# A change to a kernel

A Trainium2 kernel in raw Bass. Each change is traced through the code before it is run; then its result is given, and at the end why.

## The inputs

From the reference program:

~~~python
kernel_name = 'mk_flamingo_gated_d1_seqx_r4_2a80f2'
~~~

The reference program's inputs, by name, type and shape:

~~~text
x: float32 [4, 512, 512]
itok_BxS_13_99985: int32 [4, 512]
ctx_2048: float32 [4, 512, 512]
g_xattn: float32 [1]
g_ffn: float32 [1]
L0_ffn_gate_w: float32 [2048, 512]
L0_ffn_gate_b: float32 [2048]
L0_ffn_val_w: float32 [2048, 512]
L0_ffn_val_b: float32 [2048]
L0_ffn_out_w: float32 [512, 2048]
L0_ffn_out_b: float32 [512]
~~~

## The kernel

This version passes the check below. Parts that the changes do not touch are left out, as marked.

~~~python
import concourse.bass as bass
from concourse import mybir
from contextlib import ExitStack
def gated_block(nc, x, token_ids, ctx_w, g_xattn, g_ffn, gate_w, gate_b, val_w, val_b, out_w, out_b, out):
    f32, f16, bf16 = mybir.dt.float32, mybir.dt.float16, mybir.dt.bfloat16
    i32, u32 = mybir.dt.int32, mybir.dt.uint32
    ALU, ACT, AX = mybir.AluOpType, mybir.ActivationFunctionType, mybir.AxisListType
    P = 128
    B, S, D = x.shape
    N = B * S
    E = ctx_w.shape[0]
    KD = D // P
    H = gate_w.shape[1] // KD
    TILES = N // P
    UNITS = TILES + E - 1
    COLS = N // P
    PER_EXPERT = 25000 // E
    HC = H // D
    G = H // P
    EPS = 1e-5
    MAGIC = 12582912.0
    H_SCALE, W_SCALE, GU_SCALE = 64.0, 256.0, 4.0
    QMAX = 127.0
    CEIL = MAGIC * P
    OFF = 2 * N
    XG, XT, XS = 6, 8, 3
    MEAN, RSTD, TOKEN, ROW = D, D + 1, D + 2, D + 3
    XR = 11
    EARLY = 8
    BOTH = range(EARLY, EARLY + E - 1)
    GAMMA_SLOT = (5, 10, 14)
    PAIRS = 3 * G // 2
    SUMMED = (0, 0, 2, 5, 8, 11, 13, 14, 15, 16, 18, 20, 21, 21, 21, 21, 21, 21, 21)
    ROUNDED = (0, 0, 0, 0, 0, 0, 2, 4, 6, 8, 8, 9, 10, 12, 14, 16, 20, 24, 24, 24, 24)
    SIGNED = (0, 0, 0, 0, 0, 0, 0, 2, 4, 6, 8, 8, 9, 10, 12, 14, 16, 17, 18)
    DVE_SUM = 11
    ACT_SUMS = SUMMED[-1]
    EARLY_SLOT = 15
    WARM = 20
    HOT_POOL = 8
    COPIED = (1, 2, 4, 3, 5, 6)
    PIECES = E * KD // 2
    LOW_DVE = (E - 1) * KD // 2
    x_rows = x.rearrange("b s d -> (b s) d")
    out_rows = out.rearrange("b s d -> (b s) d")
    tok_v = token_ids.rearrange("b (q c) -> (b q) c", c=COLS)
    x1_low = nc.dram_tensor("x1_low", (EARLY * P, ROW), f32, kind="Internal").ap()
    x1_high = nc.dram_tensor("x1_high", (N - EARLY * P, ROW), f32, kind="Internal").ap()
    ctx = ExitStack()
    with ctx:
        def sb(name, shape, dt):
            return ctx.enter_context(nc.sbuf_tensor(name, shape, dt))
        def sem(name):
            return ctx.enter_context(nc.semaphore(name))
# ... lines 55 to 58 left out
        w_hi, w_lo = (w_both[:, i * E * KD * D // 2:(i + 1) * E * KD * D // 2].bitcast(f16).rearrange("p (n d) -> p n d", d=D)
                      for i in range(2))
# ... lines 61 to 65 left out
        guT_hi, guT_lo = turned[:, 2, :], turned[:, 3, :]
# ... lines 67 to 117 left out
        def areas_of(region):
            at = 0
            def area(n, dt=f32):
                nonlocal at
                v = region[:, at:at + n]
                at += n
                assert at <= region.shape[1]
                return v if dt == f32 else v.bitcast(dt)
            return area
        area = areas_of(raw_flat[:, 0:2 * G * D])
        xq = area(D)
        xi = area(D // 2, bf16)
        xiT = area(D, bf16).rearrange("p (b k m) -> p b k m", b=2, m=P)
        sc = area(16 * TILES).rearrange("p (t k) -> p t k", k=16)
        x1_in = area(XR * ROW).rearrange("p (b d) -> p b d", b=XR)
        x_frees = 6
        bias_g, bias_v, bias_o = area(H), area(H), area(D)
        g_sb = area(2 * 2 * D).rearrange("p (b d) -> p b d", b=2)
        v_sb = area(2 * 2 * D).rearrange("p (b d) -> p b d", b=2)
        y_out = xg[:, 4:6, :]
        area = areas_of(w_both[:, :])
        z = area(2 * H).rearrange("p (b d) -> p b d", b=2)
        zq = area(H)
        zi = area(H // 2, bf16)
        ziT = xg[:, 0:4, :].rearrange("p a b -> p (a b)").bitcast(bf16).rearrange("p (b h m) -> p b h m", b=2, m=P)
        banks = ctx.enter_context(nc.psum_tensor("banks", [P, 8, D], f32))
        bank = [banks[:, i, :] for i in range(8)]
        hT_ps, a_ps, guT_ps, y_ps = bank[0:4]
        small = bank[6]
        prefix_ps = small[:, 0:(COLS + 1) * E]
        perm_ps = small[:, 128:128 + UNITS]
        gam_ps = bank[7]
        def a_of(j):
            return bank[7] if isinstance(j, int) and j == 1 else a_ps
        def hT_of(j):
            return hTs[isinstance(j, int) and j == 1]
        w_pair = [banks[:, 4:6, :], banks[:, 2:4, :], banks[:, 6:8, :], banks[:, 4:6, :],
# ... lines 155 to 157 left out
        def o_of(t):
            return {TILES - 3: bank[5], TILES - 2: bank[2], TILES - 1: bank[3]}.get(t, o_ps)
# ... lines 160 to 163 left out
        mask_made, prefix_done, hot_made, perm_done = sem("mask_made"), sem("prefix_done"), sem("hot_made"), sem("perm_done")
        places_read, rows_named, hot_pool = sem("places_read"), sem("rows_named"), sem("hot_pool")
# ... lines 166 to 177 left out
        h_made, hT_done, hThi_made, hTlo_made = sem("h_made"), sem("hT_done"), sem("hThi_made"), sem("hTlo_made")
        a_done, silu_made, gu_made = sem("a_done"), sem("silu_made"), sem("gu_made")
        guT_done, guThi_made, guTlo_made = sem("guT_done"), sem("guThi_made"), sem("guTlo_made")
        y_done, x1_made = sem("y_done"), sem("x1_made")
# ... lines 182 to 184 left out
        x1_loaded = [sem(f"x1_loaded{n}") for n in range(XT)]
        xn_made, x_step, xs_made, xq_made, xi_made, x_turned = (
            sem("xn_made"), sem("x_step"), sem("xs_made"), sem("xq_made"), sem("xi_made"), sem("x_turned"))
        g_done, v_done, g_made, v_made, s_made, z_made, z_last = (
            sem("g_done"), sem("v_done"), sem("g_made"), sem("v_made"), sem("s_made"), sem("z_made"), sem("z_last"))
        zmax_made, z_step, zs_made, zq_made, zi_made, z_turned, z_read = (
            sem("zmax_made"), sem("z_step"), sem("zs_made"), *([sem(f"{name}{half}") for half in range(2)] for name in (
                "zq_made", "zi_made", "z_turned", "z_read")))
        xs2_made, zs2_made, outgam_made, bias_scaled = sem("xs2_made"), sem("zs2_made"), sem("outgam_made"), sem("bias_scaled")
        shift_step, shifts = sem("shift_step"), sem("shifts")
        o_done, o_made, biased, stored = sem("o_done"), sem("o_made"), sem("biased"), [sem("stored0"), sem("stored1")]
        block = ctx.enter_context(nc.Block())
        def flat(ap):
            return ap.rearrange("p a b -> p (a b)")
        @block.sync
        def _(sp):
            sp.dma_start(tok[:, :], tok_v).then_inc(tok_loaded, 16)
            for e in range(E):
                sp.dma_start(flat(raw[:, 2 * G + KD * e:2 * G + KD * (e + 1), :]), ctx_w[e, :, :]).then_inc(ctx_loaded[e], 16)
# ... lines 204 to 217 left out
            def stored_units(count):
                for n in range(XS):
                    sp.wait_ge(scattered[n], 16 * ((count + XS - 1 - n) // XS))
            def load_rows(t):
                if t >= XR:
                    sp.wait_ge(stored[(t - XR) % 2], 16 * ((t - XR) // 2 + 1))
                rows = x1_low[t * P:(t + 1) * P, :] if t < EARLY else x1_high[(t - EARLY) * P:(t - EARLY + 1) * P, :]
                sp.dma_start(x1_in[:, t % XR, :], rows).then_inc(x1_loaded[t % XT], 16)
            def turn_x(t):
                sp.wait_ge(xi_made, t + 1)
                if t >= 2:
                    sp.wait_ge(v_done, 2 * (t - 1))
                sp.dma_start_transpose(xiT[:, t % 2, :, :], xi).then_inc(x_turned, 16)
            def turn_z(t, half):
                sp.wait_ge(zi_made[half], t + 1)
                if t == 0:
                    sp.wait_ge(x1_made, UNITS)
                if t >= 2:
                    sp.wait_ge(z_read[half], t - 1)
                sp.dma_start_transpose(ziT[:, t % 2, half * G // 2:(half + 1) * G // 2, :],
                                       zi[:, half * H // 2:(half + 1) * H // 2]).then_inc(z_turned[half], 16)
            sp.wait_ge(signed, x_frees)
            stored_units(EARLY)
            sp.wait_ge(low_scattered, 16 * len(BOTH))
            for t in range(EARLY):
                load_rows(t)
            sp.wait_ge(signed, G)
            sp.dma_start(bias_g, gate_b.partition_broadcast(P)).then_inc(bias_loaded, 16)
            sp.dma_start(bias_v, val_b.partition_broadcast(P)).then_inc(bias_loaded, 16)
            sp.dma_start(bias_o, out_b.partition_broadcast(P)).then_inc(bias_loaded, 16)
            turn_x(0)
            turn_x(1)
            stored_units(UNITS)
            for t in range(EARLY, XR):
                load_rows(t)
            for t in range(TILES):
                if t >= 1:
                    turn_z(t - 1, 0)
                    turn_z(t - 1, 1)
                if t + 2 < TILES:
                    turn_x(t + 2)
                if t >= 4 and t + 7 < TILES:
                    load_rows(t + 7)
            turn_z(TILES - 1, 1)
            turn_z(TILES - 1, 0)
            for n in range(2):
                sp.wait_ge(stored[n], 16 * TILES // 2)
        @block.gpsimd
        def _(pool):
            nc.gpsimd.memset(one[:, :], 1.0).then_inc(consts32, 1)
            nc.gpsimd.memset(mask[:, COLS, :], 0.0).then_inc(consts16, 1)
            nc.gpsimd.memset(ones16[:, :], 1.0).then_inc(consts16, 1)
            nc.gpsimd.memset(before16[:, :], 1.0).then_inc(consts_made, 1)
# ... lines 271 to 277 left out
            for ap, pattern, first, step in ((iota_unit, [[P, UNITS]], 0, 0), (iota_id, [[1, COLS]], 1, COLS),
                                             (iota_place, [[P, UNITS]], 0, 1), (iota_col, [[1, P]], 0, 0)):
                nc.gpsimd.iota(ap, pattern=pattern, base=first, channel_multiplier=step,
                               allow_small_or_imprecise_dtypes=True).then_inc(consts32, 1)
            for ap, value in ((halves[:, 0, :], -0.5), (halves[:, 1, :], EPS),
                              (magic[:, 0:1], MAGIC), (magic[:, 1:2], -MAGIC), (ones32[:, :], 1.0)):
# ... lines 284 to 286 left out
            def gather(j):
                if j >= XG:
                    pool.wait_ge(x1_made, j - XG + 1)
                nc.gpsimd.indirect_dma_start(
                    out=xg[:, j % XG, :], out_offset=None, in_=x_rows,
                    in_offset=bass.IndirectOffsetOnAxis(ap=gather_at[:, j:j + 1], axis=0)).then_inc(gathered[j % XG], 16)
            def scatter_to(j, rows, high, scattered_to):
                nc.gpsimd.indirect_dma_start(
                    out=rows, out_offset=bass.IndirectOffsetOnAxis(ap=scatter_at[:, high, j:j + 1], axis=0),
                    in_=x1_sb[:, j % XS, :], in_offset=None, bounds_check=rows.shape[0] - 1, oob_is_err=False,
                ).then_inc(scattered_to, 16)
# ... lines 298 to 311 left out
            def rstd_of(var, to, eps, minus_half, eps_const, made):
                nc.gpsimd.tensor_tensor(eps, var, eps_const, ALU.add).then_inc(eps_added, 1)
                eps_adds[0] += 1
                pool.wait_ge(eps_added, eps_adds[0])
                nc.gpsimd.tensor_tensor(to, eps, minus_half, ALU.pow).then_inc(made, 1)
            def unit_rstd(j):
                pool.wait_ge(unit_aggr, j + 1)
                if j >= 2:
                    pool.wait_ge(h_made, j - 1)
                n = j % 2
                rstd_of(mean_var[:, n, 1:2], rstd[:, n:n + 1], var_eps[:, 0, n:n + 1], halves[:, 0, 0:1], halves[:, 1, 0:1], rstd_made)
            rstds = [0]
            def tile_rstd(t):
                pool.wait_ge(x1_loaded[t % XT], 16 * (t // XT + 1))
                of = x1_in[:, t % XR, RSTD:RSTD + 1]
                rstd_of(of, of, var_eps[:, 1, 0:1], halves[:, 0, 0:1], halves[:, 1, 0:1], tile_rstds)
                rstds[0] += 1
                pool.wait_ge(tile_rstds, rstds[0])
                mean = x1_in[:, t % XR, MEAN:MEAN + 1]
                nc.gpsimd.tensor_scalar(mean, mean, of, -1.0, ALU.mult, ALU.mult).then_inc(shifts, 1)
            def first_rstds(count):
                for t in range(count):
                    pool.wait_ge(x1_loaded[t % XT], 16 * (t // XT + 1))
                of, mean = x1_in[:, 0:count, RSTD], x1_in[:, 0:count, MEAN]
                rstd_of(of, of, var_eps[:, 1, 0:count], halves[:, 0, 0:count], halves[:, 1, 0:count], tile_rstds)
                rstds[0] += 1
                pool.wait_ge(tile_rstds, rstds[0])
                nc.gpsimd.tensor_tensor(mean, mean, of, ALU.mult).then_inc(shift_step, 1)
                pool.wait_ge(shift_step, 1)
                nc.gpsimd.tensor_scalar(mean, mean, one[:, 0:1], -1.0, ALU.mult, ALU.mult).then_inc(shifts, count)
            def w_low(p):
                pool.wait_ge(w_scaled, p - LOW_DVE + 1)
                nc.gpsimd.tensor_tensor(flat(w_lo[:, 2 * p:2 * p + 2, :]), flat(raw[:, 2 * G + 2 * p:2 * G + 2 * p + 2, :]),
                                        flat(w_hi[:, 2 * p:2 * p + 2, :]), ALU.subtract).then_inc(wlo_pool, 1)
            def name(j):
                if j >= XS:
                    pool.wait_ge(scattered[j % XS], 16 * (j // XS))
                if j - XS in BOTH:
                    pool.wait_ge(low_scattered, 16 * (j - XS - EARLY + 1))
                nc.gpsimd.tensor_copy(x1_sb[:, j % XS, TOKEN:ROW].bitcast(u32), gather_at[:, j:j + 1]).then_inc(named, 1)
            def round_pair(p):
                m = p // (G // 2)
                if p % (G // 2) == 0:
                    pool.wait_ge(gam_made, m + 1)
                    for q in range(4):
                        pool.wait_ge(raw_loaded[4 * m + q], 16)
                w = flat(raw[:, 2 * p:2 * p + 2, :])
                nc.gpsimd.tensor_scalar(w, w, inv_gam[:, m:m + 1], magic[:, 0:1], ALU.mult, ALU.add).then_inc(rounded, 1)
            def z_pair(t, c, width=2 * D):
                pool.wait_ge(s_made, 2 * t + c + 1)
                pool.wait_ge(v_made, 2 * t + c + 1)
                nc.gpsimd.tensor_tensor(z[:, t % 2, 2 * D * c:2 * D * c + width], g_sb[:, c, 0:width],
                                        v_sb[:, c, 0:width], ALU.mult).then_inc(z_made, 1)
            pool.wait_ge(consts32, 10)
            pool.wait_ge(rows_named, 1)
            for c in range(HOT_POOL):
                nc.gpsimd.tensor_scalar(row_hot[:, c, :], iota_col, row_f[:, c:c + 1], None, ALU.is_equal).then_inc(hot_pool, 1)
            pool.wait_ge(gather_ready, 1)
            for j in range(3):
                gather(j)
            unit_rstd(0)
            gather(3)
            unit_rstd(1)
            unit_rstd(2)
            for j in range(UNITS + 2):
# ... lines 377 to 380 left out
                if j == UNITS + 1:
                    pool.wait_ge(y_done, UNITS)
                    z_pair(0, 0)
                if j + 4 < UNITS:
# ... lines 385 to 400 left out
            def unshift_z(t):
                pool.wait_ge(zq_made[1], t + 1)
                if t >= 1:
                    pool.wait_ge(z_turned[1], 16 * t)
                nc.gpsimd.tensor_scalar(zi[:, H // 2:H], zq[:, H // 2:H], magic[:, 1:2], one[:, 0:1],
                                        ALU.add, ALU.mult).then_inc(zi_made[1], 1)
            def add_bias(t):
                pool.wait_ge(xn_made, t + 1)
                v = x1_in[:, t % XR, 0:D]
                nc.gpsimd.tensor_tensor(v, v, bias_o, ALU.add).then_inc(biased, 1)
            def store(t):
                pool.wait_ge(o_made, t + 1)
                row_at = x1_in[:, t % XR, TOKEN:ROW].bitcast(u32)
                nc.gpsimd.indirect_dma_start(
                    out=out_rows, out_offset=bass.IndirectOffsetOnAxis(ap=row_at, axis=0),
                    in_=y_out[:, t % 2, :], in_offset=None).then_inc(stored[t % 2], 16)
            for t in range(TILES):
                if t >= 2:
# ... lines 419 to 436 left out
        def _(pe):
            pe.wait_ge(consts16, 3)
            pe.wait_ge(mask_made, 1)
            mask_flat = flat(mask[:, :, :])
            nc.tensor.matmul(prefix_ps, before16[:, :], mask_flat, start=True, stop=False)
            for s in range(1, COLS + 1):
                last = nc.tensor.matmul(prefix_ps[:, s * E:], ones16[:, :], mask_flat[:, 0:(COLS + 1 - s) * E],
                                        start=False, stop=(s == COLS))
            last.then_inc(prefix_done, 1)
            pe.wait_ge(unit_hot_made, 1)
            for c in range(COLS):
                if c < HOT_POOL:
                    pe.wait_ge(hot_pool, c + 1)
                else:
                    pe.wait_ge(hot_made, c - HOT_POOL + 1)
                last = nc.tensor.matmul(perm_ps, row_hot[:, c, :], unit_hot[:, 1, c, :],
                                        start=(c == 0), stop=(c == COLS - 1))
            last.then_inc(perm_done, 1)
            pe.wait_ge(whi_made, 1)
            for i in range(WARM):
                nc.tensor.matmul(a_ps, w_hi[:, 0, 0:P], w_hi[:, 1, :], start=True, stop=True)
            def turn_h(j):
                pe.wait_ge(h_made, j + 1)
                for k in range(KD):
                    last = nc.tensor.transpose(hT_ps[:, k * P:(k + 1) * P], h_sb[:, k * P:(k + 1) * P], ident32[:, :])
                last.then_inc(hT_done, 1)
            def expert_of(j):
                return pe.value_load(expert_row[0:1, bass.ds(j, 1)], min_val=0, max_val=(E - 1) * KD)
            def product(acc, hi, lo, e4, experts=None, between=None):
                if experts is not None:
                    pe.wait_ge(whi_made, experts * KD // 2)
                for i, (a, w) in enumerate(((hi, w_hi), (lo, w_hi), (hi, w_lo))):
                    if i == 2 and experts is not None:
                        pe.wait_ge(wlo_made, min(experts * KD // 2, LOW_DVE))
                        if experts == E:
                            pe.wait_ge(wlo_pool, PIECES - LOW_DVE)
                    if i == 1 and between is not None:
                        between()
                    for k in range(KD):
                        last = nc.tensor.matmul(acc[:, :], a[:, k * P:(k + 1) * P], flat(w[:, bass.ds(e4 + k, 1), :]),
                                                start=(k == 0 and i == 0), stop=(k == KD - 1 and i == 2))
                return last
            def turn_gu(j):
                pe.wait_ge(gu_made, j + 1)
                for k in range(KD):
                    last = nc.tensor.transpose(guT_ps[:, k * P:(k + 1) * P], gu_sb[:, k * P:(k + 1) * P], ident32[:, :])
                last.then_inc(guT_done, 1)
            def sum_gamma(m):
                pe.wait_ge(abs_summed, min(G // 2 * (m + 1), ACT_SUMS))
                if m == 2:
                    pe.wait_ge(abs_summed_dve, PAIRS - ACT_SUMS)
                pe.wait_ge(consts32, 10)
                if m:
                    pe.wait_ge(gam_made, m)
                of = slice(G // 2 * m, G // 2 * (m + 1))
                nc.tensor.matmul(gam_ps[:, of], ones32[:, :], abs_sum[:, of], start=True, stop=True).then_inc(gam_done, 1)
            def slot(j, before=True, unit=True, after=True, gamma=None, between=None):
                first = isinstance(j, int) and j == 1
                if first:
                    pe.wait_ge(wlo_made, 3)
                if before and not first:
                    turn_gu(j - 1)
                if unit:
                    e4 = expert_of(j)
                    pe.wait_ge(hTlo_made, j + 1)
                    product(a_of(j), *hT_of(j), e4, j + 1 if isinstance(j, int) and j < E else None, between).then_inc(a_done, 1)
                if gamma is not None:
                    sum_gamma(gamma)
                if first:
                    turn_gu(j - 1)
                if after:
                    turn_h(j + 1)
                if before:
                    e4 = expert_of(j - 1)
                    pe.wait_ge(guTlo_made, j)
                    if not (isinstance(j, int) and j == 1):
                        pe.wait_ge(x1_made, j - 1)
                    product(y_ps, guT_hi, guT_lo, e4).then_inc(y_done, 1)
            turn_h(0)
            pe.wait_ge(experts_ready, 1)
            def turn_second():
                pe.wait_ge(hTlo_made, 1)
                turn_h(1)
            slot(0, before=False, after=False, between=turn_second)
            for j in range(1, GAMMA_SLOT[2] + 1):
                slot(j, gamma=GAMMA_SLOT.index(j) if j in GAMMA_SLOT else None)
            with pe.Fori(GAMMA_SLOT[2] + 1, UNITS - 1) as j:
                slot(j)
            slot(UNITS - 1, after=False)
            def gate(t, n, c, pair, start=False):
                if not start:
                    pe.wait_ge(v_made, n - 1)
                for b in range(2):
                    for k in range(KD):
                        last = nc.tensor.matmul(ring[pair][:, b, :], flat(xiT[:, bass.ds(t % 2, 1), k, :]),
                                                tern[:, k * HC + 2 * c + b, :], start=(k == 0), stop=(k == KD - 1))
                last.then_inc(g_done, 1)
            def val(t, n, c, pair, start=False):
                if not start:
                    pe.wait_ge(g_made, n)
                for b in range(2):
                    for k in range(KD):
                        last = nc.tensor.matmul(ring[pair][:, b, :], flat(xiT[:, bass.ds(t % 2, 1), k, :]),
                                                tern[:, G + k * HC + 2 * c + b, :], start=(k == 0), stop=(k == KD - 1))
                last.then_inc(v_done, 1)
            def down(t, half, start=False, to=o_ps, order=(0, 1)):
                pe.wait_ge(z_turned[half], 16 * (t + 1))
                if half == order[0] and to is o_ps:
                    if start:
                        pe.wait_ge(signed, PAIRS)
                    else:
                        pe.wait_ge(o_made, t)
                for k in range(half * G // 2, (half + 1) * G // 2):
                    last = nc.tensor.matmul(to, flat(ziT[:, bass.ds(t % 2, 1), k, :]), tern[:, 2 * G + k, :],
                                            start=(k == order[0] * G // 2), stop=(k == (order[1] + 1) * G // 2 - 1))
                last.then_inc(z_read[half], 1)
            def ffn_slot(t, third, downs=True, start_down=False):
                pe.wait_ge(x_turned, 16 * (t + 1))
                gate(t, 2 * t, 0, third)
                val(t, 2 * t, 0, (third + 1) % 3)
                if downs:
                    down(t - 3, 0, start_down)
                gate(t, 2 * t + 1, 1, (third + 2) % 3)
                val(t, 2 * t + 1, 1, third)
                if downs:
                    down(t - 3, 1)
            turn_gu(UNITS - 1)
            pe.wait_ge(x_turned, 16)
            pe.wait_ge(signed, G)
            gate(0, 0, 0, 0, start=True)
            val(0, 0, 0, 1, start=True)
            e4 = expert_of(UNITS - 1)
            pe.wait_ge(guTlo_made, UNITS)
            pe.wait_ge(x1_made, UNITS - 1)
            product(y_ps, guT_hi, guT_lo, e4).then_inc(y_done, 1)
            pe.wait_ge(g_made, 1)
            gate(0, 1, 1, 0, start=True)
            pe.wait_ge(v_made, 1)
            val(0, 1, 1, 1, start=True)
            pe.wait_ge(x1_made, UNITS)
            ffn_slot(1, 2, downs=False)
            ffn_slot(2, 0, downs=False)
            ffn_slot(3, 1, start_down=True)
            with pe.Fori(0, 3) as r:
# ... lines 581 to 596 left out
        def _(act):
            act.wait_ge(consts32, 1)
            nc.scalar.activation(tanh_g[:, 0:1], one[:, :], ACT.Silu).then_inc(silu_first, 1)
            def w_high(p):
                if p % 2 == 0:
                    act.wait_ge(ctx_loaded[p // 2], 16)
                nc.scalar.activation(flat(w_hi[:, 2 * p:2 * p + 2, :]), flat(raw[:, 2 * G + 2 * p:2 * G + 2 * p + 2, :]),
                                     ACT.Copy, scale=W_SCALE).then_inc(whi_made, 1)
            def w_copy(p):
                if p == 2:
                    act.wait_ge(places_read, 1)
                elif p == 5:
                    act.wait_ge(gu_made, 2)
                elif p == 3 or p == 4:
                    act.wait_ge(wlo_made, 1 if p == 3 else 4)
                nc.scalar.activation(flat(w_pair[p]), flat(raw[:, 2 * G + 2 * p:2 * G + 2 * p + 2, :]),
                                     ACT.Copy, scale=W_SCALE).then_inc(w_copied, 1)
            def w_scale(p):
                act.wait_ge(whi_made, p + 1)
                w = flat(raw[:, 2 * G + 2 * p:2 * G + 2 * p + 2, :])
                nc.scalar.activation(w, w, ACT.Copy, scale=W_SCALE).then_inc(w_scaled, 1)
# ... lines 618 to 629 left out
            def h_hi(j):
                act.wait_ge(hT_done, j + 1)
                nc.scalar.activation(hT_of(j)[0], hT_ps[:, :], ACT.Copy, scale=H_SCALE).then_inc(hThi_made, 1)
            def silu(j):
                act.wait_ge(a_done, j + 1)
                nc.scalar.activation(gu_sb[:, :], a_of(j)[:, :], ACT.Silu, scale=1 / (H_SCALE * W_SCALE)).then_inc(silu_made, 1)
            def gu_hi(j):
                act.wait_ge(guT_done, j + 1)
                nc.scalar.activation(guT_hi, guT_ps[:, :], ACT.Copy, scale=GU_SCALE).then_inc(guThi_made, 1)
            def sum_abs(p):
                act.wait_ge(raw_loaded[p // 2], 16)
                if p:
                    act.wait_ge(abs_summed, p)
                if p == G:
                    act.wait_ge(high_ready, 1)
                nc.scalar.activation(flat(tern[:, 2 * p:2 * p + 2, :]), flat(raw[:, 2 * p:2 * p + 2, :]), ACT.Abs,
                                     accum_out=abs_sum[:, p:p + 1]).then_inc(abs_summed, 1)
            def sign_pair(p):
                act.wait_ge(rounded, p + 1)
                nc.scalar.activation(flat(tern[:, bass.ds(2 * p, 2), :]), flat(raw[:, bass.ds(2 * p, 2), :]), ACT.Sign,
                                     bias=magic[:, 1:2]).then_inc(signed, 1)
# ... lines 651 to 655 left out
            def slot(j):
# ... lines 657 to 682 left out
                for p in signs[first_sign:]:
                    sign_pair(p)
            def x_round(t):
                act.wait_ge(xs_made, t + 1)
                if not (isinstance(t, int) and t == 0):
                    act.wait_ge(xi_made, t)
                nc.scalar.activation(xq, xn, ACT.Identity, scale=flat(sc[:, bass.ds(t, 1), 2:3]),
                                     bias=magic[:, 0:1]).then_inc(xq_made, 1)
            def x_unshift(t):
                act.wait_ge(xq_made, t + 1)
                if not (isinstance(t, int) and t == 0):
                    act.wait_ge(x_turned, 16 * t)
                nc.scalar.activation(xi, xq, ACT.Identity, bias=magic[:, 1:2]).then_inc(xi_made, 1)
            def z_round(t, half, start=False):
                act.wait_ge(zs_made, t + 1)
                if not start:
                    act.wait_ge(zi_made[half], t)
                a, b = half * H // 2, (half + 1) * H // 2
                nc.scalar.activation(zq[:, a:b], flat(z[:, bass.ds(t % 2, 1), a:b]), ACT.Identity,
                                     scale=flat(sc[:, bass.ds(t, 1), 12:13]), bias=magic[:, 0:1]).then_inc(zq_made[half], 1)
            def norm(t):
                act.wait_ge(shifts, t + 1)
                if not (isinstance(t, int) and t == 0):
                    act.wait_ge(xq_made, t)
                of = flat(x1_in[:, bass.ds(t % XR, 1), :])
                nc.scalar.activation(xn, of[:, 0:D], ACT.Identity, scale=of[:, RSTD:RSTD + 1],
                                     bias=of[:, MEAN:MEAN + 1]).then_inc(xn_made, 1)
            def unshift_z(t, start=False):
                act.wait_ge(zq_made[0], t + 1)
                if not start:
                    act.wait_ge(z_turned[0], 16 * t)
                nc.scalar.activation(zi[:, 0:H // 2], zq[:, 0:H // 2], ACT.Identity, bias=magic[:, 1:2]).then_inc(zi_made[0], 1)
            def silu_gate(t, c):
                act.wait_ge(g_made, 2 * t + c + 1)
                nc.scalar.activation(g_sb[:, c, :], g_sb[:, c, :], ACT.Silu).then_inc(s_made, 1)
            def ffn_slot(t, before=True, start=False, after=True, ahead=True, last=False):
                silu_gate(t, 0)
                if start:
                    for p in range(PAIRS - 3, PAIRS):
                        sign_pair(p)
                if before:
                    z_round(t - 1, 0, start)
                    if last:
                        silu_gate(t, 1)
                    unshift_z(t - 1, start)
                    z_round(t - 1, 1, start)
                if not last:
                    silu_gate(t, 1)
                if after:
                    x_round(t + 2)
                    x_unshift(t + 2)
                if ahead:
                    norm(t + 3)
            for j in range(UNITS):
                slot(j)
            gu_hi(UNITS - 1)
            silu_gate(0, 0)
            x_round(2)
            x_unshift(2)
            norm(3)
            silu_gate(0, 1)
            for p in range(SIGNED[-1], PAIRS - 3):
                sign_pair(p)
            act.wait_ge(y_done, UNITS)
            ffn_slot(1, start=True)
            with act.Fori(2, TILES - 3) as t:
                ffn_slot(t)
            ffn_slot(TILES - 3, ahead=False)
            ffn_slot(TILES - 2, after=False, ahead=False)
            ffn_slot(TILES - 1, after=False, ahead=False, last=True)
            z_round(TILES - 1, 0)
        @block.vector
        def _(dve):
            steps = [0]
            def then(ins):
                steps[0] += 1
                ins.then_inc(route_step, 1)
                dve.wait_ge(route_step, steps[0])
# ... lines 761 to 767 left out
            for k in range(1, E - 1):
                v.tensor_tensor(mask[:, 0:COLS, k], ge[:, k - 1, :], ge[:, k, :], ALU.subtract)
            v.tensor_copy(mask[:, 0:COLS, E - 1], ge[:, E - 2, :]).then_inc(mask_made, 1)
            v.memset(base[:, 0:1], 0.0)
            dve.wait_ge(prefix_done, 1)
# ... lines 773 to 780 left out
            then(v.tensor_scalar(unit_a, slot_f, -(P - 1) / 2, CEIL, ALU.add, ALU.add))
            then(v.tensor_scalar(unit_f, unit_a, -CEIL, None, ALU.add))
            v.tensor_tensor(row_f, slot_f, unit_f, ALU.subtract).then_inc(rows_named, 1)
            dve.wait_ge(consts32, 10)
            then(v.tensor_tensor(unit_hot[:, 0, :, :], iota_unit.unsqueeze(1).broadcast_to([P, COLS, UNITS]),
                                 unit_f.unsqueeze(2).broadcast_to([P, COLS, UNITS]), ALU.is_equal))
            v.tensor_tensor(unit_hot[:, 1, :, :], unit_hot[:, 0, :, :],
                            iota_id.unsqueeze(2).broadcast_to([P, COLS, UNITS]), ALU.mult).then_inc(unit_hot_made, 1)
            dve.wait_ge(rows_named, 1)
            for c in range(HOT_POOL, COLS):
                v.tensor_scalar(row_hot[:, c, :], iota_col, row_f[:, c:c + 1], None, ALU.is_equal).then_inc(hot_made, 1)
            dve.wait_ge(perm_done, 1)
            v.tensor_scalar(gather_at[:, :], perm_ps, -1.0, 0.0, ALU.add, ALU.max).then_inc(gather_ready, 1)
            then(v.tensor_scalar(exp_f[:, 0, :], iota_unit, base[:, 1:2], None, ALU.is_ge))
            for k in range(2, E):
                then(v.scalar_tensor_tensor(exp_f[:, k - 1, :], iota_unit, base[:, k:k + 1],
                                            exp_f[:, k - 2, :], ALU.is_ge, ALU.add))
            v.tensor_scalar(expert_row[:, :], exp_f[0:1, E - 2, :], float(KD), None, ALU.mult).then_inc(experts_ready, 1)
            def w_low(p):
                dve.wait_ge(whi_made, p + 1)
                dve.wait_ge(w_copied, COPIED[p])
                v.scalar_tensor_tensor(flat(w_lo[:, 2 * p:2 * p + 2, :]), flat(w_pair[p]), 1.0,
                                       flat(w_hi[:, 2 * p:2 * p + 2, :]), ALU.mult, ALU.subtract).then_inc(wlo_made, 1)
            def unit_rows(j):
                return flat(xg[:, bass.ds(j % XG, 1), :])
            def norm(j):
                dve.wait_ge(rstd_made, j + 1)
                n = j % 2
                v.tensor_scalar(h_sb[:, :], unit_rows(j), mean_var[:, n, 0:1], rstd[:, n:n + 1],
                                ALU.subtract, ALU.mult).then_inc(h_made, 1)
            def unit_stats(j):
                dve.wait_ge(gathered[j % XG], j // XG * 16 + 16)
                if j:
                    dve.wait_ge(unit_aggr, j)
                v.bn_stats(bn6[:, 0, :], unit_rows(j)).then_inc(unit_bn, 1)
                dve.wait_ge(unit_bn, j + 1)
                if j >= 2:
                    dve.wait_ge(h_made, j - 1)
                v.bn_aggr(mean_var[:, j % 2, :], bn6[:, 0, :]).then_inc(unit_aggr, 1)
            def h_low(j):
                dve.wait_ge(hThi_made, j + 1)
                v.scalar_tensor_tensor(hT_of(j)[1], hT_ps[:, :], H_SCALE, hT_of(j)[0], ALU.mult, ALU.subtract).then_inc(hTlo_made, 1)
            def gu(j):
                dve.wait_ge(silu_made, j + 1)
                v.scalar_tensor_tensor(gu_sb[:, :], a_of(j)[:, :], 1 / (H_SCALE * W_SCALE), gu_sb[:, :],
                                       ALU.mult, ALU.mult).then_inc(gu_made, 1)
            def gu_low(j):
                dve.wait_ge(guThi_made, j + 1)
                v.scalar_tensor_tensor(guT_lo, guT_ps[:, :], GU_SCALE, guT_hi, ALU.mult, ALU.subtract).then_inc(guTlo_made, 1)
            def x1(j):
                dve.wait_ge(y_done, j + 1)
                if j >= XS:
                    dve.wait_ge(scattered[j % XS], 16 * (j // XS))
                if j - XS in BOTH:
                    dve.wait_ge(low_scattered, 16 * (j - XS - EARLY + 1))
                v.scalar_tensor_tensor(x1_sb[:, j % XS, 0:D], y_ps[:, :], y_scale[:, 0:1], xg[:, j % XG, :],
                                       ALU.mult, ALU.add).then_inc(x1_made, 1)
            def x1_bn_stats(j):
                dve.wait_ge(x1_made, j + 1)
                v.bn_stats(bn6[:, 1, :], x1_sb[:, j % XS, 0:D]).then_inc(x1_bn, 1)
            def x1_aggr(j):
                dve.wait_ge(x1_bn, j + 1)
                v.bn_aggr(x1_sb[:, j % XS, MEAN:MEAN + 2], bn6[:, 1, :]).then_inc(x1_stats, 1)
            def gamma(m):
                dve.wait_ge(gam_done, m + 1)
                v.tensor_reduce(gam_sum[:, m:m + 1], gam_ps[:, G // 2 * m:G // 2 * (m + 1)], AX.X, ALU.add).then_inc(gam_step, 1)
                dve.wait_ge(gam_step, 2 * m + 1)
                v.tensor_scalar(gam[:, m:m + 1], gam_sum[:, m:m + 1], 1 / (H * D), 1e-5, ALU.mult, ALU.max).then_inc(gam_step, 1)
                dve.wait_ge(gam_step, 2 * m + 2)
                v.reciprocal(inv_gam[:, m:m + 1], gam[:, m:m + 1]).then_inc(gam_made, 1)
            def padding_before():
                then(v.tensor_tensor(padding, ceiled, prefix_ps[:, COLS * E:(COLS + 1) * E], ALU.subtract))
                for k in range(1, E):
                    v.tensor_scalar(shift[:, k - 1, :], iota_unit, base[:, k:k + 1], padding[:, k - 1:k], ALU.is_ge, ALU.mult)
                then(v.tensor_scalar(absent, perm_ps, 0.5, float(OFF), ALU.is_lt, ALU.mult))
                v.tensor_tensor(place_of, iota_place, absent, ALU.add).then_inc(places_read, 1)
            def scatter_places():
                dve.wait_ge(places_read, 1)
                for k in range(1, E - 1):
                    then(v.tensor_tensor(place_of, place_of, shift[:, k - 1, :], ALU.subtract))
                then(v.tensor_tensor(place_of, place_of, shift[:, E - 2, :], ALU.subtract))
                v.tensor_scalar(scatter_at[:, 0, :], place_of, 0.0, None, ALU.add).then_inc(scatter_ready, 1)
            def high_places():
                then(v.tensor_scalar(absent, place_of, float(EARLY * P), float(OFF), ALU.is_lt, ALU.mult))
                v.scalar_tensor_tensor(scatter_at[:, 1, :], place_of, -float(EARLY * P), absent,
                                       ALU.add, ALU.add).then_inc(high_ready, 1)
            def sum_abs(p):
                dve.wait_ge(raw_loaded[p // 2], 16)
                v.tensor_reduce(abs_sum[:, p:p + 1], flat(raw[:, 2 * p:2 * p + 2, :]), AX.X, ALU.add,
                                apply_absolute_value=True).then_inc(abs_summed_dve, 1)
            w_low(0)
            w_low(1)
# ... lines 873 to 883 left out
            dve.wait_ge(tanh_made, 1)
            v.tensor_scalar(y_scale[:, :], tanh_g[:, 0:1], 1 / (GU_SCALE * W_SCALE), None, ALU.mult).then_inc(yscale_made, 1)
            dve.wait_ge(yscale_made, 1)
            def col(t, k):
                return sc[:, t, k:k + 1]
            def x_max(t):
                dve.wait_ge(xn_made, t + 1)
                v.tensor_reduce(col(t, 0), xn, AX.X, ALU.max, apply_absolute_value=True).then_inc(x_step, 1)
            def x_gamma(t):
                dve.wait_ge(x_step, 2 * t + 1)
                v.tensor_scalar(col(t, 1), col(t, 0), 1e-5, 1 / QMAX, ALU.max, ALU.mult).then_inc(x_step, 1)
            def x_scales(t):
                dve.wait_ge(x_step, 2 * t + 2)
                v.reciprocal(col(t, 2), col(t, 1)).then_inc(xs_made, 1)
                v.tensor_scalar(col(t, 3), gam[:, 0:1], col(t, 1), None, ALU.mult).then_inc(xs2_made, 1)
                v.tensor_scalar(col(t, 4), gam[:, 1:2], col(t, 1), None, ALU.mult).then_inc(xs2_made, 1)
            def pre_gate(t, c):
                n = 2 * t + c
                if c == 0:
                    dve.wait_ge(xs2_made, 2 * (t + 1))
                dve.wait_ge(g_done, n + 1)
                if n >= 2:
                    dve.wait_ge(z_made, n - 1)
                v.scalar_tensor_tensor(g_sb[:, c, :], flat(ring[(4 * t + 2 * c + 1) % 3 if t else 0]), col(t, 3), bias_g[:, 2 * c * D:2 * (c + 1) * D],
                                       ALU.mult, ALU.add).then_inc(g_made, 1)
            def pre_val(t, c):
                n = 2 * t + c
                dve.wait_ge(v_done, n + 1)
                if n >= 2:
                    dve.wait_ge(z_made, n - 1)
                v.scalar_tensor_tensor(v_sb[:, c, :], flat(ring[(4 * t + 2 * c + 2) % 3 if t else 1]), col(t, 4), bias_v[:, 2 * c * D:2 * (c + 1) * D],
                                       ALU.mult, ALU.add).then_inc(v_made, 1)
            def z_max(t, c):
                dve.wait_ge(z_made, 2 * t + c + 1)
                v.tensor_reduce(col(t, 5 + c), z[:, t % 2, 2 * D * c:2 * D * (c + 1)], AX.X, ALU.max,
                                apply_absolute_value=True).then_inc(zmax_made, 1)
            def z_max_both(t):
                dve.wait_ge(zmax_made, 2 * t + 2)
                v.tensor_scalar(col(t, 9), col(t, 5), col(t, 6), 1e-5, ALU.max, ALU.max).then_inc(z_step, 1)
            def z_gamma(t):
                dve.wait_ge(z_step, 2 * t + 1)
                v.tensor_scalar(col(t, 11), col(t, 9), 1 / QMAX, None, ALU.mult).then_inc(z_step, 1)
            def z_scales(t):
                dve.wait_ge(z_step, 2 * t + 2)
                v.reciprocal(col(t, 12), col(t, 11)).then_inc(zs_made, 1)
                v.tensor_scalar(col(t, 13), col(t, 11), out_gam[:, 0:1], None, ALU.mult).then_inc(zs2_made, 1)
            def finish(t):
                dve.wait_ge(z_read[0 if t == TILES - 1 else 1], t + 1)
                dve.wait_ge(biased, t + 1)
                dve.wait_ge(zs2_made, t + 1)
                if t == 0:
                    dve.wait_ge(x1_made, UNITS)
                if t >= 2:
                    dve.wait_ge(stored[t % 2], 16 * (t // 2))
                v.scalar_tensor_tensor(y_out[:, t % 2, :], o_of(t), col(t, 13), x1_in[:, t % XR, 0:D],
                                       ALU.mult, ALU.add).then_inc(o_made, 1)
            for j in range(UNITS):
# ... lines 941 to 968 left out
                if j == UNITS - 1:
                    dve.wait_ge(bias_loaded, 48)
                    v.tensor_tensor(out_gam[:, :], gam[:, 2:3], tanh_g[:, 1:2], ALU.mult).then_inc(outgam_made, 1)
                    v.tensor_scalar(bias_o, bias_o, tanh_g[:, 1:2], None, ALU.mult).then_inc(bias_scaled, 1)
                if j >= 1:
                    x1(j - 1)
# ... lines 975 to 1014 left out
            dve.wait_ge(v_made, 2 * TILES)
            v.tensor_tensor(z[:, t % 2, H - D:H], g_sb[:, 1, last], v_sb[:, 1, last], ALU.mult).then_inc(z_last, 1)
            z_max(t, 0)
            dve.wait_ge(z_last, 1)
            z_max(t, 1)
            z_max_both(t)
            z_gamma(t)
            z_scales(t)
            half = slice(H // 2, H)
            dve.wait_ge(zs_made, TILES)
            dve.wait_ge(zi_made[1], t)
            v.tensor_scalar(zq[:, half], z[:, t % 2, half], col(t, 12), MAGIC, ALU.mult, ALU.add).then_inc(zq_made[1], 1)
            for half in (1, 0):
                dve.wait_ge(zq_made[half], TILES)
                dve.wait_ge(z_turned[half], 16 * t)
                v.tensor_scalar(zi[:, half * H // 2:(half + 1) * H // 2], zq[:, half * H // 2:(half + 1) * H // 2],
                                -MAGIC, None, ALU.add).then_inc(zi_made[half], 1)
            for t in range(TILES - 4, TILES):
                finish(t)
_INS = ["x", "itok_BxS_13_99985", "ctx_2048", "g_xattn", "g_ffn", "L0_ffn_gate_w", "L0_ffn_gate_b",
        "L0_ffn_val_w", "L0_ffn_val_b", "L0_ffn_out_w", "L0_ffn_out_b"]
def kernel(**inputs):
    import numpy as np
    import concourse.bacc as bacc
    from concourse.bass_utils import run_bass_kernel_spmd as run
    nc = bacc.Bacc("TRN2", target_bir_lowering=False, num_devices=1)
    arrays, args = {}, []
    for name in _INS:
# ... lines 1043 to 1050 left out
        args.append(nc.dram_tensor(f"in_{name}", a.shape, mybir.dt.from_np(a.dtype), kind="ExternalInput").ap())
    out = nc.dram_tensor("out_0", inputs["x"].shape, mybir.dt.float32, kind="ExternalOutput").ap()
# ... lines 1053 to 1055 left out
~~~

## The check

Each version is built for the chip and then run in the instruction-level simulator with its race detector on. The run must end, and the outputs must be finite and agree with the reference within bounds. A version can fail by a data race, a semaphore race, a deadlock, NaN or inf, wrong values, a read of memory that it has not written, or a refusal by the build. The simulator fills memory that was never written with NaN and refuses most reads of bytes that still belong to an earlier tile. The race detector takes semaphore waits and drains, with what follows from them, as order. Queue order serves between TensorE's matmuls and transposes, except in the row-tile case below; on another engine it does not order a compute instruction's write after an earlier compute instruction's read, whatever the distance. It also counts as data races, when nothing orders them, two engines on one PSUM bank and 32-partition quadrant, reads included; two matmuls from different row tiles of one tiling mode into one bank and quadrant; and two Pool instructions in which different Q7 cores both read or both write the same 16 partitions, the cores being counted from each operand's start partition. A wait on an engine's compute instruction covers its earlier compute instructions. Most reads of SBUF or PSUM bytes last written under another tensor's name are refused, padding included.

## Change 1, to the kernel above

~~~diff
--- before.py
+++ after.py
@@ -37,7 +37,7 @@
     ACT_SUMS = SUMMED[-1]
     EARLY_SLOT = 15
     WARM = 20
-    HOT_POOL = 8
+    HOT_DVE = 13
     COPIED = (1, 2, 4, 3, 5, 6)
     PIECES = E * KD // 2
     LOW_DVE = (E - 1) * KD // 2
@@ -129,12 +129,13 @@
         xi = area(D // 2, bf16)
         xiT = area(D, bf16).rearrange("p (b k m) -> p b k m", b=2, m=P)
         sc = area(16 * TILES).rearrange("p (t k) -> p t k", k=16)
-        x1_in = area(XR * ROW).rearrange("p (b d) -> p b d", b=XR)
+        x1_in = area(-(-XR * ROW // 8) * 8)[:, 0:XR * ROW].rearrange("p (b d) -> p b d", b=XR)
         x_frees = 6
         bias_g, bias_v, bias_o = area(H), area(H), area(D)
         g_sb = area(2 * 2 * D).rearrange("p (b d) -> p b d", b=2)
         v_sb = area(2 * 2 * D).rearrange("p (b d) -> p b d", b=2)
         y_out = xg[:, 4:6, :]
+        zi_last = g_sb[:, 0, :].bitcast(bf16)
         area = areas_of(w_both[:, :])
         z = area(2 * H).rearrange("p (b d) -> p b d", b=2)
         zq = area(H)
@@ -191,6 +192,7 @@
             sem("zmax_made"), sem("z_step"), sem("zs_made"), *([sem(f"{name}{half}") for half in range(2)] for name in (
                 "zq_made", "zi_made", "z_turned", "z_read")))
         xs2_made, zs2_made, outgam_made, bias_scaled = sem("xs2_made"), sem("zs2_made"), sem("outgam_made"), sem("bias_scaled")
+        z_turned_last = [sem(f"z_turned_last{half}") for half in range(2)]
         shift_step, shifts = sem("shift_step"), sem("shifts")
         o_done, o_made, biased, stored = sem("o_done"), sem("o_made"), sem("biased"), [sem("stored0"), sem("stored1")]
         block = ctx.enter_context(nc.Block())
@@ -234,8 +236,10 @@
                     sp.wait_ge(x1_made, UNITS)
                 if t >= 2:
                     sp.wait_ge(z_read[half], t - 1)
+                last = t == TILES - 1
+                of = zi_last if last else zi
                 sp.dma_start_transpose(ziT[:, t % 2, half * G // 2:(half + 1) * G // 2, :],
-                                       zi[:, half * H // 2:(half + 1) * H // 2]).then_inc(z_turned[half], 16)
+                                       of[:, half * H // 2:(half + 1) * H // 2]).then_inc((z_turned_last if last else z_turned)[half], 16)
             sp.wait_ge(signed, x_frees)
             stored_units(EARLY)
             sp.wait_ge(low_scattered, 16 * len(BOTH))
@@ -247,14 +251,17 @@
             sp.dma_start(bias_o, out_b.partition_broadcast(P)).then_inc(bias_loaded, 16)
             turn_x(0)
             turn_x(1)
+            turn_x(2)
             stored_units(UNITS)
             for t in range(EARLY, XR):
                 load_rows(t)
             for t in range(TILES):
+                if t == 1:
+                    turn_x(t + 2)
                 if t >= 1:
                     turn_z(t - 1, 0)
                     turn_z(t - 1, 1)
-                if t + 2 < TILES:
+                if 1 < t < TILES - 2:
                     turn_x(t + 2)
                 if t >= 4 and t + 7 < TILES:
                     load_rows(t + 7)
@@ -364,7 +371,7 @@
                                         v_sb[:, c, 0:width], ALU.mult).then_inc(z_made, 1)
             pool.wait_ge(consts32, 10)
             pool.wait_ge(rows_named, 1)
-            for c in range(HOT_POOL):
+            for c in range(HOT_DVE, COLS):
                 nc.gpsimd.tensor_scalar(row_hot[:, c, :], iota_col, row_f[:, c:c + 1], None, ALU.is_equal).then_inc(hot_pool, 1)
             pool.wait_ge(gather_ready, 1)
             for j in range(3):
@@ -445,10 +452,10 @@
             last.then_inc(prefix_done, 1)
             pe.wait_ge(unit_hot_made, 1)
             for c in range(COLS):
-                if c < HOT_POOL:
-                    pe.wait_ge(hot_pool, c + 1)
+                if c < HOT_DVE:
+                    pe.wait_ge(hot_made, c + 1)
                 else:
-                    pe.wait_ge(hot_made, c - HOT_POOL + 1)
+                    pe.wait_ge(hot_pool, c - HOT_DVE + 1)
                 last = nc.tensor.matmul(perm_ps, row_hot[:, c, :], unit_hot[:, 1, c, :],
                                         start=(c == 0), stop=(c == COLS - 1))
             last.then_inc(perm_done, 1)
@@ -462,16 +469,21 @@
                 last.then_inc(hT_done, 1)
             def expert_of(j):
                 return pe.value_load(expert_row[0:1, bass.ds(j, 1)], min_val=0, max_val=(E - 1) * KD)
-            def product(acc, hi, lo, e4, experts=None, between=None):
+            def product(acc, hi, lo, e4, low_made, experts=None, between=None):
                 if experts is not None:
                     pe.wait_ge(whi_made, experts * KD // 2)
-                for i, (a, w) in enumerate(((hi, w_hi), (lo, w_hi), (hi, w_lo))):
-                    if i == 2 and experts is not None:
+                passes = [(hi, w_hi), (hi, w_lo), (lo, w_hi)]
+                if experts is not None and experts > 1:
+                    passes[1:] = passes[:0:-1]
+                for i, (a, w) in enumerate(passes):
+                    if i == 2 and between is not None:
+                        between()
+                    if w is w_lo and experts is not None:
                         pe.wait_ge(wlo_made, min(experts * KD // 2, LOW_DVE))
                         if experts == E:
                             pe.wait_ge(wlo_pool, PIECES - LOW_DVE)
-                    if i == 1 and between is not None:
-                        between()
+                    if a is lo:
+                        pe.wait_ge(*low_made)
                     for k in range(KD):
                         last = nc.tensor.matmul(acc[:, :], a[:, k * P:(k + 1) * P], flat(w[:, bass.ds(e4 + k, 1), :]),
                                                 start=(k == 0 and i == 0), stop=(k == KD - 1 and i == 2))
@@ -498,8 +510,9 @@
                     turn_gu(j - 1)
                 if unit:
                     e4 = expert_of(j)
-                    pe.wait_ge(hTlo_made, j + 1)
-                    product(a_of(j), *hT_of(j), e4, j + 1 if isinstance(j, int) and j < E else None, between).then_inc(a_done, 1)
+                    pe.wait_ge(hThi_made, j + 1)
+                    product(a_of(j), *hT_of(j), e4, (hTlo_made, j + 1),
+                            j + 1 if isinstance(j, int) and j < E else None, between).then_inc(a_done, 1)
                 if gamma is not None:
                     sum_gamma(gamma)
                 if first:
@@ -508,10 +521,10 @@
                     turn_h(j + 1)
                 if before:
                     e4 = expert_of(j - 1)
-                    pe.wait_ge(guTlo_made, j)
+                    pe.wait_ge(guThi_made, j)
                     if not (isinstance(j, int) and j == 1):
                         pe.wait_ge(x1_made, j - 1)
-                    product(y_ps, guT_hi, guT_lo, e4).then_inc(y_done, 1)
+                    product(y_ps, guT_hi, guT_lo, e4, (guTlo_made, j)).then_inc(y_done, 1)
             turn_h(0)
             pe.wait_ge(experts_ready, 1)
             def turn_second():
@@ -540,7 +553,10 @@
                                                 tern[:, G + k * HC + 2 * c + b, :], start=(k == 0), stop=(k == KD - 1))
                 last.then_inc(v_done, 1)
             def down(t, half, start=False, to=o_ps, order=(0, 1)):
-                pe.wait_ge(z_turned[half], 16 * (t + 1))
+                if order == (1, 0):
+                    pe.wait_ge(z_turned_last[half], 16)
+                else:
+                    pe.wait_ge(z_turned[half], 16 * (t + 1))
                 if half == order[0] and to is o_ps:
                     if start:
                         pe.wait_ge(signed, PAIRS)
@@ -566,9 +582,9 @@
             gate(0, 0, 0, 0, start=True)
             val(0, 0, 0, 1, start=True)
             e4 = expert_of(UNITS - 1)
-            pe.wait_ge(guTlo_made, UNITS)
+            pe.wait_ge(guThi_made, UNITS)
             pe.wait_ge(x1_made, UNITS - 1)
-            product(y_ps, guT_hi, guT_lo, e4).then_inc(y_done, 1)
+            product(y_ps, guT_hi, guT_lo, e4, (guTlo_made, UNITS)).then_inc(y_done, 1)
             pe.wait_ge(g_made, 1)
             gate(0, 1, 1, 0, start=True)
             pe.wait_ge(v_made, 1)
@@ -718,6 +734,9 @@
             def ffn_slot(t, before=True, start=False, after=True, ahead=True, last=False):
                 silu_gate(t, 0)
                 if start:
+                    x_round(t + 2)
+                    x_unshift(t + 2)
+                    norm(t + 3)
                     for p in range(PAIRS - 3, PAIRS):
                         sign_pair(p)
                 if before:
@@ -744,7 +763,7 @@
             for p in range(SIGNED[-1], PAIRS - 3):
                 sign_pair(p)
             act.wait_ge(y_done, UNITS)
-            ffn_slot(1, start=True)
+            ffn_slot(1, start=True, after=False, ahead=False)
             with act.Fori(2, TILES - 3) as t:
                 ffn_slot(t)
             ffn_slot(TILES - 3, ahead=False)
@@ -787,7 +806,7 @@
             v.tensor_tensor(unit_hot[:, 1, :, :], unit_hot[:, 0, :, :],
                             iota_id.unsqueeze(2).broadcast_to([P, COLS, UNITS]), ALU.mult).then_inc(unit_hot_made, 1)
             dve.wait_ge(rows_named, 1)
-            for c in range(HOT_POOL, COLS):
+            for c in range(HOT_DVE):
                 v.tensor_scalar(row_hot[:, c, :], iota_col, row_f[:, c:c + 1], None, ALU.is_equal).then_inc(hot_made, 1)
             dve.wait_ge(perm_done, 1)
             v.tensor_scalar(gather_at[:, :], perm_ps, -1.0, 0.0, ALU.add, ALU.max).then_inc(gather_ready, 1)
@@ -1024,10 +1043,10 @@
             dve.wait_ge(zs_made, TILES)
             dve.wait_ge(zi_made[1], t)
             v.tensor_scalar(zq[:, half], z[:, t % 2, half], col(t, 12), MAGIC, ALU.mult, ALU.add).then_inc(zq_made[1], 1)
+            dve.wait_ge(z_made, 2 * TILES - 1)
             for half in (1, 0):
                 dve.wait_ge(zq_made[half], TILES)
-                dve.wait_ge(z_turned[half], 16 * t)
-                v.tensor_scalar(zi[:, half * H // 2:(half + 1) * H // 2], zq[:, half * H // 2:(half + 1) * H // 2],
+                v.tensor_scalar(zi_last[:, half * H // 2:(half + 1) * H // 2], zq[:, half * H // 2:(half + 1) * H // 2],
                                 -MAGIC, None, ALU.add).then_inc(zi_made[half], 1)
             for t in range(TILES - 4, TILES):
                 finish(t)
~~~

### Trace

**Step 1. Hunks in order.**
- `HOT_POOL = 8` becomes `HOT_DVE = 13`.
- `x1_in` is padded to a multiple of 8 floats, and `zi_last` aliases `g_sb[:, 0, :]` as bf16.
- New semaphores `z_turned_last` are added. `turn_z` uses them and `zi_last` for the last tile.
- SP issues `turn_x(2)` before `stored_units(UNITS)`, and `turn_x(3)` before `turn_z(0, ·)`.
- Pool makes `row_hot` columns 13 to 15 and DVE 0 to 12. PE's waits follow.
- `product` gets `low_made`, a new pass order and a later `between`. Its callers wait on `hThi_made`/`guThi_made`.
- `down` waits on `z_turned_last` when `order == (1, 0)`.
- ACT in `ffn_slot(1)` moves `x_round(3)`, `x_unshift(3)`, `norm(4)` ahead of the signs and `z_round`.
- The DVE tail waits on `z_made`, drops `z_turned`, and writes `zi_last`.

**Step 2. Sizes.** `SUMMED` has 19 entries, one per unit, and PAIRS = 24 gives G = 16, H = 2048. D = 512 (one bank), KD = 4, and E = 4, TILES = COLS = 16, UNITS = 19 fit together.

**Step 3. `row_hot` split.** DVE increments `hot_made` 13 times; PE waits `c + 1` for c = 0..12, ending at 13. Pool increments `hot_pool` three times; PE waits `c - HOT_DVE + 1`, that is 1, 2, 3. Both producers wait for `rows_named`, and the columns are disjoint. Every printed use of `HOT_POOL` is replaced. The same instruction form already ran on both engines, on SBUF operands.

**Step 4. Space and alignment.** `-(-XR * ROW // 8) * 8` with 11·515 = 5665 gives 5672. The running sum is xq 512, xi 256, xiT 512, sc 256 (1536), x1_in to 7208, biases 4608 to 11816, g_sb 2048 and v_sb 2048 to 15912. The region holds 2·16·512 = 16384, so the assert holds. `g_sb` begins at byte 47264 = 32·1477 of the region. The padding therefore keeps the 32-byte alignment that the Trainium skill asks of a DMA transpose (DMA: Bandwidth & Descriptors), relative to the region's start. `g_sb[:, 0, :]` is 1024 floats, exactly 2048 bf16.
The moved areas lie in slots freed by `signed >= G`. The eight early rows end at 1536 + 4120 = 5656, inside the 6144 floats that `x_frees = 6` pairs release.

**Step 5. Can `zi_last` overwrite live gate data?** The last readers of `g_sb[:, 0]` are ACT's `silu_gate(15, 0)` and Pool's `z_pair(15, 0)`. `z_pair` waits on `s_made`, then increments `z_made`. `dve.wait_ge(z_made, 2 * TILES - 1)` waits for 31, the same count `z_max(15, 0)` asks for. `z_last` reads `g_sb[:, 1, ...]`, the other half. No later gate write exists. All of it is one tensor, `raw`, by name.

**Step 6. Dropped wait on `z_turned[half]`.** It protected `zi` from being overwritten while tile 14's transpose read it. DVE no longer writes `zi`. What about `zi_made`, now pushed to 16 perhaps before SP's wait for 15? For half 0, DVE waits `zq_made[0] >= 16`, whose `z_round(15, 0)` waited `zi_made[0] >= 15`. For half 1, DVE itself waits `zi_made[1]` at 15. So increment 16 always follows the fifteenth and neither wait can be met by the wrong one.
Tile 14's and tile 15's transposes may now be in flight together. They are on one SP stream, so the skill's two-stream corruption does not apply. Each has its own semaphore, which removes the shared-count hazard. `ziT` slot 1 is guarded by `z_read[half] >= 14`, tile 13's reads.

**Step 7. `down`'s condition.** The printed calls use the default order, so they wait on `z_turned`, which reaches 240 after tile 14. The tail calls are left out. `finish` waits on `z_read[0]` only for the last tile, and SP turns half 1 first there, which fits `order=(1, 0)` for tile 15 alone.

**Step 8. `product` pass order.** For `experts` None or 1 it is hi·w_hi, hi·w_lo, lo·w_hi. For 2 to 4, `passes[:0:-1]` is [lo·w_hi, hi·w_lo], the old order. Start at i = 0, stop at i = 2, one bank, no second group in between: `between` writes bank 0, the accumulator is bank 1.
All callers pass `low_made`. `a is lo` and `w is w_lo` compare the same objects.

**Step 9. Is something exposed by starting on the high half alone?** While PE writes bank 1, DVE's `h_low` reads bank 0. While PE writes bank 3, `gu_low` reads bank 2. The two halves are separate slices (`turned[:, 2, :]`, `turned[:, 3, :]`). The low wait still sits inside each product, before `turn_h(j + 1)` or the next `turn_gu` rewrites the PSUM source. Accumulator reuse is guarded by `gu_made` through `turn_gu`, by `wlo_made >= 3` for j = 1 (bank 7, and bank 3 after `w_low(1)`), and by `x1_made`.
`gu_hi(j)` rewrites `guT_hi` only after `guT_done`, which follows the previous y product on PE.

**Step 10. Unit 0: can the new order deadlock?** PE now waits `wlo_made >= 2` before `turn_second`, so `turn_h(1)` depends on `w_low(1)`. DVE issues `w_low(0)`, `w_low(1)` ahead of any `norm` or `h_low`; only definitions are printed between `experts_ready` and them. They need `w_copied` 2. Since `hT_done` 1 needs `norm(0)`, which follows those, ACT must copy pairs 0 and 1 before `h_hi(0)` even in the earlier version. No cycle through `turn_h(1)`.

**Step 11. SP order.** `turn_x(2)` waits `xi_made >= 3` and `v_done >= 2`. ACT's `x_unshift(2)` needs `x_turned` 32 and `silu_gate(0, 0)`. PE's `val(0, 1)` needs `g_made` 1 and `v_made` 1. None waits for rows 8 to 10: had `first_rstds` needed them, `turn_x(0)` would already have hung. `turn_x(3)` waits `xi_made` 4 and `v_done` 4; `val(1, 1)` needs `g_made` 3, whose `pre_gate(1, 0)` needs `z_made` 1, from `z_pair(0, 0)`. Nothing there needs `turn_z(0)`. In the loop, `1 < t < TILES - 2` gives turns 4 to 15, so each x tile is turned once.

**Step 12. ACT order in slot 1.** `x_round(3)` waits `xs_made` 4 and `xi_made` 3; `norm(3)` ran earlier. `x_unshift(3)` waits `x_turned` 48, which `turn_x(2)` gives. `norm(4)` waits `xq_made` 4, itself after `x_max(3)` read `xn`, and `shifts` 5. Suspicion: Pool might give shift 5 only after `unshift_z(0)`, which needs `z_round(0, 1)`, now behind `norm(4)`. Likewise DVE might place `x_max(3)` behind `z_max(1, 1)`. Those loop lines and the count of `first_rstds` are left out. This remains the one open dependency. The printed support is that eight rows are loaded ahead and `first_rstds` takes a count. Slot 1's call passes `after=False, ahead=False`, so nothing runs twice.

**Step 13. Weighing.** No printed line gives a race or a cycle. The riskiest new access is the write to `zi_last` over `g_sb`, closed by `dve.wait_ge(z_made, 2 * TILES - 1)`. The residual risk is a hang at `norm(4)` or `x_round(3)` through unseen order on Pool or DVE. The forecast is a pass.

Verdict before the run: it passes the check (chance of passing: 80 in 100).

### Result

The version passed the check.

## Why change 1 passed

A near version failed with a semaphore race:

~~~text
SemaphoreRace: PE (I-4831) waits for semaphore $209 z_turned1 >= 240, which can be met by SP (I-252) (incremented it to 240) and also by SP (I-255) (incremented it to 256): on hardware the wait may pass after either.
~~~

From that version to this one (the hunks that bear on the fault; 2 others are left out):

~~~diff
--- before.py
+++ after.py
@@ -193,4 +193,5 @@
                 "zq_made", "zi_made", "z_turned", "z_read")))
         xs2_made, zs2_made, outgam_made, bias_scaled = sem("xs2_made"), sem("zs2_made"), sem("outgam_made"), sem("bias_scaled")
+        z_turned_last = [sem(f"z_turned_last{half}") for half in range(2)]
         shift_step, shifts = sem("shift_step"), sem("shifts")
         o_done, o_made, biased, stored = sem("o_done"), sem("o_made"), sem("biased"), [sem("stored0"), sem("stored1")]
@@ -236,7 +237,8 @@
                 if t >= 2:
                     sp.wait_ge(z_read[half], t - 1)
-                of = zi_last if t == TILES - 1 else zi
+                last = t == TILES - 1
+                of = zi_last if last else zi
                 sp.dma_start_transpose(ziT[:, t % 2, half * G // 2:(half + 1) * G // 2, :],
-                                       of[:, half * H // 2:(half + 1) * H // 2]).then_inc(z_turned[half], 16)
+                                       of[:, half * H // 2:(half + 1) * H // 2]).then_inc((z_turned_last if last else z_turned)[half], 16)
             sp.wait_ge(signed, x_frees)
             stored_units(EARLY)
@@ -547,5 +554,8 @@
                 last.then_inc(v_done, 1)
             def down(t, half, start=False, to=o_ps, order=(0, 1)):
-                pe.wait_ge(z_turned[half], 16 * (t + 1))
+                if order == (1, 0):
+                    pe.wait_ge(z_turned_last[half], 16)
+                else:
+                    pe.wait_ge(z_turned[half], 16 * (t + 1))
                 if half == order[0] and to is o_ps:
                     if start:
~~~

The place most likely to break is the overlap of the last two z transposes. In the kernel before the change DVE ran `dve.wait_ge(z_turned[half], 16 * t)`, t = 15, before writing `zi`. So `zi_made` 16, and with it the tile 15 transpose, could come only after `z_turned[half]` had reached 240. The change drops that wait and writes `zi_last`, so both transposes may be in flight.

In the near version both still incremented `z_turned[half]`. Its message says PE's wait for `z_turned1 >= 240` can be met by SP I-252 (to 240) and by I-255 (to 256). By the counts these are `turn_z(14, 1)` and `turn_z(15, 1)`. The Trainium skill's DMA page states the rule: two DMAs in flight on one semaphore can fill each other's count, so a wait for the first one's count can pass before the first has landed; the page's cure is one semaphore per in-flight slot.

Here `.then_inc((z_turned_last if last else z_turned)[half], 16)` and `pe.wait_ge(z_turned_last[half], 16)` separate the counts: `z_turned` stops at 240, and each `z_turned_last` has one increment. The overwrite of `g_sb` is held back by `dve.wait_ge(z_made, 2 * TILES - 1)`, 31, the count that `z_pair(15, 0)` gives. No run on a chip is shown.

The trace in hindsight. The forecast was right. Step 6 decided it: it saw that tiles 14 and 15 may be in flight together and that separate semaphores remove the shared count, which the near run confirms.

Step 9 is false for unit 0: "before `turn_h(j + 1)`". There `between()` calls `turn_h(1)` ahead of `pe.wait_ge(*low_made)`; what protects bank 0 is `pe.wait_ge(hTlo_made, 1)` in `turn_second`.

Step 7 rested on left-out tail calls for `order=(1, 0)`. Steps 10 and 11 inferred left-out ACT and Pool order. Step 12 left open a hang at `x_round(3)` or `norm(4)`; the run ended, so that cycle does not exist.

To carry over. When a change removes the wait that kept two DMAs on one semaphore apart, check whether a wait for the earlier count can be met by the later DMA, its increment being ordered neither after that wait nor after the increments the wait counted; if so, give the newly overlapping DMA its own semaphore and move its consumer's wait to it.
